# A change to a kernel

A Trainium2 kernel in raw Bass. Each change is traced through the code before it is run; then its result is given, and at the end why.

## The inputs

From the reference program:

~~~python
kernel_name = 'mk_gnn_preln_d2_gnn_r8_a70aa5'
~~~

The reference program's inputs, by name, type and shape:

~~~text
x: float32 [12500, 32]
src: int32 [200000]
dst: int32 [200000]
edge_attr_4: float32 [200000, 4]
node_vec1: float32 [12500, 1]
node_vec1_n2: float32 [12500, 1]
L1_gnn_W1: float32 [64, 64]
L1_gnn_b1: float32 [64]
L1_gnn_W2: float32 [64, 128]
L1_gnn_b2: float32 [128]
L1_gnn_W3: float32 [128, 64]
L1_gnn_b3: float32 [64]
L1_gnn_W4: float32 [64, 32]
L1_gnn_b4: float32 [32]
~~~

## The kernel

This version passes the check below. Parts that the changes do not touch are left out, as marked.

~~~python
from contextlib import ExitStack
import concourse.bass as bass
from concourse import mybir
ALU = mybir.AluOpType
ACT = mybir.ActivationFunctionType
AX = mybir.AxisListType
F32 = mybir.dt.float32
BF16 = mybir.dt.bfloat16
I32 = mybir.dt.int32
I16 = mybir.dt.int16
F32R = mybir.dt.float32r
P = 128
N = 12500
E = 200000
D = 32
H = 64
H2 = 2 * H
NP = 125
NT = N // NP
WIN = P
SUB = 4
GE = SUB * P
RING = 8
DEEP = 4
LEAD = 7
NG = -(-E // (GE * RING)) * RING
NIT = NG // RING
NSUB = NG * SUB
PADE = NSUB * P - E
NBLK = -(-NSUB // P)
LASTQ = NSUB - (NBLK - 1) * P
REALQ = (E - (NBLK - 1) * P * P) // P
REALR = E - (NBLK - 1) * P * P - REALQ * P
GB = P // SUB
EPS = 1e-5
CUTS = [0, 8, 20, 40, 60, 80, 92, NT]
NC = len(CUTS) - 1
CT = max(b - a for a, b in zip(CUTS, CUTS[1:]))
TC = 512 // (2 * H)
STAGES = 2
PW = 2
HTS = 4
OT = 512 // D
NOUT = -(-NT // OT)
def slot(u, lag):
    return (u - lag) % RING
class Turn:
    def __init__(self, number, i, earlier):
        self.number = number
        self.group = i * RING
        self.before = earlier + i
    def valid(self, u, lag):
        return self.number is None or 0 <= RING * self.number + u - lag < NG
def run_steps(eng, step, head, tail, sweep):
    earlier = sweep * NIT
    for u in range(RING - head, RING):
        step(Turn(-1, -1, earlier), u)
    for u in range(RING):
        step(Turn(0, 0, earlier), u)
    with eng.Fori(1, NIT - 1) as i:
        for u in range(RING):
            step(Turn(None, i, earlier), u)
    for u in range(RING):
        step(Turn(NIT - 1, NIT - 1, earlier), u)
    for u in range(tail):
        step(Turn(NIT, NIT, earlier), u)
def wait_slot(eng, sems, i, u, lag, unit=1):
    r = len(sems)
    c = (u - lag) // r + 1
    if i.number is not None and i.number * (RING // r) + c <= 0:
        return
    eng.wait_ge(sems[(u - lag) % r], (i.before * (RING // r) + c) * unit)
def build(nc, x, src, dst, nv1, nv2, W1, b1, W2, b2, W3, b3, W4, b4, out):
    ctx = ExitStack()
    with ctx:
        def sb(name, shape, dt=F32):
            return ctx.enter_context(nc.sbuf_tensor(name, shape, dt))
        def sem(name):
            return ctx.enter_context(nc.semaphore(name))
        def ring(name, n=DEEP):
            return [sem(f"{name}{u}") for u in range(n)]
        wtab = nc.dram_tensor("wtab", [N, 2 * D], F32).ap()
        qtab = nc.dram_tensor("qtab", [N, H], F32).ap()
        ptab = nc.dram_tensor("ptab", [N + WIN, H], F32).ap()
        gmin_d = nc.dram_tensor("gmin_d", [NBLK * GB], F32).ap()
        gmax_d = nc.dram_tensor("gmax_d", [NBLK * GB], F32).ap()
        rel_d = nc.dram_tensor("rel_d", [NSUB, P], I16).ap()
        xs = sb("xs", [NP, NT, D])
        tmp = sb("tmp", [NP, NT, D])
        sq = sb("sq", [NP, NT, D])
# ... lines 91 to 101 left out
        ident = sb("ident", [P, P])
        identr = sb("identr", [P, P], F32R)
# ... lines 104 to 108 left out
        ones3 = sb("ones3", [3, P], BF16)
        dstT = sb("dstT", [P, NSUB])
        srcT = sb("srcT", [P, NSUB], I32)
# ... lines 112 to 114 left out
        base0 = sb("base0", [P, NG])
        gtop = sb("gtop", [P, NG])
        base_f = sb("base_f", [P, NG])
        base_i = sb("base_i", [P, NG], I32)
        base_row = sb("base_row", [P, NBLK])
        span = sb("span", [P, 1])
        span_i = sb("span_i", [P, 1], I32)
        idx = sb("idx", [P, RING, SUB], I32)
        BW = NBLK * P
        raw = sb("raw", [P, max(2 * BW + BW // 2, STAGES * 2 * CT * H)])
        dst_r, src_r = (raw[:, k * BW:(k + 1) * BW].rearrange("p (b e) -> p b e", e=P) for k in range(2))
# ... lines 126 to 129 left out
        S = sb("S", [P, DEEP, SUB, WIN], F32R)
        relb = sb("relb", [P, DEEP, GE], I16)
        RW = 2 * H + 2
# ... lines 133 to 137 left out
        ST = ST.rearrange("p (r e) -> p r e", r=DEEP)
        psplit = psplit.rearrange("p (r c) -> p r c", r=2)
        h3 = h3.rearrange("p (r k c) -> p r k c", r=2, k=SUB)
        split = l1buf[0:NP, 0:NT * 2 * D].rearrange("p (t c d) -> p t c d", t=NT, c=2)
# ... lines 142 to 146 left out
        w1a = sb("w1a", [P, H])
        w1b = sb("w1b", [P, H])
        wpq = sb("wpq", [P, PW, 2 * H])
        wpq_hi = sb("wpq_hi", [P, PW, 2 * H], F32R)
        wpq_lo = sb("wpq_lo", [P, PW, 2 * H], F32R)
# ... lines 152 to 155 left out
        brow = sb("brow", [3, H])
        bpart = sb("bpart", [3, 3, H], BF16)
        bmask = sb("bmask", [3, 3, H])
        b3s = sb("b3s", [3, SUB, H], BF16)
        w4s = sb("w4s", [P, D])
        b4b = sb("b4b", [NP, D])
        hT = sb("hT", [P, HTS, NP], F32R)
        bank = [ctx.enter_context(nc.psum_tensor(f"bank{n}", [P, 512], F32)) for n in range(8)]
        x_in, dst_in, src_in, w_in = sem("x_in"), sem("dst_in"), sem("src_in"), sem("w_in")
        const = sem("const")
        pool = sem("pool")
        rel_ready = sem("rel_ready")
        dve = sem("dve")
        rmm_T, idx_T = sem("rmm_T"), sem("idx_T")
        g_out, g_in, rel_out = sem("g_out"), sem("g_in"), sem("rel_out")
        wtab_out, z_out = sem("wtab_out"), sem("z_out")
        agg_mm, x1_ready, centred, squared, var_ready, std_ready, normed, h_ready = (
            sem(n) for n in ("agg_mm", "x1_ready", "centred", "squared", "var_ready", "std_ready", "normed",
                             "h_ready"))
        w_ready, w_hi, w_lo, h_hi = sem("w_ready"), sem("w_hi"), sem("w_lo"), sem("h_hi")
        hT_mm, hT_ready, tab_mm, tab_ready = (sem(n) for n in ("hT_mm", "hT_ready", "tab_mm", "tab_ready"))
        acc_zero, res_ready, out_mm, fin, out_s = (
            sem(n) for n in ("acc_zero", "res_ready", "out_mm", "fin", "out_s"))
        stage_out = [sem(f"stage_out{n}") for n in range(STAGES)]
        go = [sem("go0"), sem("go1")]
# ... lines 181 to 189 left out
        act1, act2, hi3, lo3 = ring("act1_"), ring("act2_"), ring("hi3_"), ring("lo3_")
        def bc(ap, n):
            return ap.unsqueeze(2).to_broadcast([ap.shape[0], ap.shape[1], n])
        def part(ap, half):
            return ap[:, half * H:half * H + H + 2]
        def chunk(c):
            return slice(CUTS[c], CUTS[c + 1])
        at = {}
        xd = x.rearrange("(p t) d -> p t d", t=NT)
        od = out.rearrange("(p t) d -> p t d", t=NT)
        accn = acc[:, 0:N].rearrange("f (p t) -> f t p", t=NT)
        NPE = NP + NP % 2
        SPLIT = NP // 16 * 16
        PARTS = [(0, SPLIT), (SPLIT, NP)]
        per = 512 // P
        NTB = -(-NBLK // per)
        last = NBLK - 1
        def stored(r):
            return len(range(r, NC, STAGES)) * 64
        def nsweeps(eng):
            return eng.value_load(span_i[0:1, 0:1], min_val=1, max_val=-(-N // WIN))
        block = ctx.enter_context(nc.Block())
        @block.vector
        def _(v):
            n = [0]
            def link(ins):
                n[0] += 1
                ins.then_inc(dve, 1)
            def settle():
                v.wait_ge(dve, n[0])
            def centre(l, c):
                k = chunk(c)
                link(nc.vector.tensor_reduce(mu[:, k], xs[:, k, :], AX.X, ALU.add))
                settle()
                link(nc.vector.tensor_scalar(mu[:, k], mu[:, k], 1.0 / D, None, ALU.mult))
                settle()
                nc.vector.tensor_tensor(tmp[:, k, :], xs[:, k, :], bc(mu[:, k], D), ALU.subtract)\
                    .then_inc(centred, 1)
            def variance(l, c):
                v.wait_ge(squared, l * NC + c + 1)
                nc.vector.tensor_reduce(var[:, chunk(c)], sq[:, chunk(c), :], AX.X, ALU.add)\
                    .then_inc(var_ready, 1)
            def normalise(l, c):
                k = chunk(c)
                v.wait_ge(std_ready, l * NC + c + 1)
                link(nc.vector.reciprocal(rstd[:, k], std[:, k]))
                settle()
                nc.vector.tensor_tensor(tmp[:, k, :], tmp[:, k, :], bc(rstd[:, k], D), ALU.mult)\
                    .then_inc(normed, 1)
            def sweep_start(l, s):
                nc.vector.tensor_tensor(relT[:, :].rearrange("p (g k) -> p g k", k=SUB),
                                        dstT[:, :].rearrange("p (g k) -> p g k", k=SUB),
                                        bc(base_f[:, :], SUB), ALU.subtract).then_inc(windows[l], 1)
                nc.vector.tensor_scalar(base_i[:, :], base_f[:, :], float(N), None, ALU.min)\
                    .then_inc(windows[l], 1)
                v.wait_ge(windows[l], s * 6 + 2)
                c = E // P
                nc.vector.memset(relT[:, c + 1:NSUB], -1.0).then_inc(windows[l], 1)
                nc.vector.memset(relT[E - c * P:P, c:c + 1], -1.0).then_inc(windows[l], 1)
                v.wait_ge(windows[l], s * 6 + 4)
                v.sem_inc(go[l], 1)
            def sweep_end(l, s):
                for sm in added[l]:
                    v.wait_ge(sm, (s + 1) * (NG // DEEP))
                nc.vector.tensor_scalar(base_f[:, :], base_f[:, :], float(WIN), None, ALU.add)\
                    .then_inc(windows[l], 1)
                nc.vector.tensor_scalar(negid[:, :], negid[:, :], float(-WIN), None, ALU.add)\
                    .then_inc(windows[l], 1)
                v.wait_ge(windows[l], s * 6 + 6)
            def copy_index(l, i, u):
                if i.valid(u, -LEAD):
                    k = slot(u, -LEAD)
                    wait_slot(v, gathered[l], i, u, RING - LEAD, 16 * SUB)
                    g = i.group + u + LEAD
                    nc.vector.tensor_copy(idx[:, k, :], srcT[:, bass.ds(g * SUB, SUB)])\
                        .then_inc(idx_ready[l][k % DEEP], 1)
            def build_S(l, i, u, lag):
                if i.valid(u, lag):
                    s = slot(u, lag) % DEEP
                    wait_slot(v, sums[l], i, u, DEEP + lag)
                    g = i.group + u - lag
                    nc.vector.tensor_tensor(
                        S[:, s, :, :], iota_f[:, :].unsqueeze(1).to_broadcast([P, SUB, WIN]),
                        bc(relT[:, bass.ds(g * SUB, SUB)], WIN), ALU.is_equal).then_inc(s_built[l][s], 1)
            def add_sums(l, rows, banks, i, u, lag):
                if not i.valid(u, lag):
                    return
                base = v.value_load(base_i[0:1, bass.ds(i.group + u - lag, 1)], min_val=0, max_val=N)
                wait_slot(v, sums[l], i, u, lag)
                wait_slot(v, added[l], i, u, lag + 1)
                s = slot(u, lag)
                nc.vector.tensor_tensor(acc[0:rows, bass.ds(base, WIN)], acc[0:rows, bass.ds(base, WIN)],
                                        banks[s % 2][0:rows, 0:WIN], ALU.add).then_inc(added[l][s % DEEP], 1)
            v.wait_ge(const, 2)
            link(nc.vector.tensor_copy(iota_f[:, :], iota_i[:, :]))
            link(nc.vector.tensor_copy(negid[:, :], negid_i[:, :]))
            link(nc.vector.memset(epsc[:, :], EPS))
            link(nc.vector.memset(rmm[:, :, :], 0.0))
            link(nc.vector.memset(zrow[:, :], 0.0))
            at["zeros"] = n[0]
            settle()
            v.wait_ge(dst_in, 16 * 5)
            link(nc.vector.tensor_copy(dst_r[:, 0:last, :], dst_i[:, 0:last, :]))
            link(nc.vector.tensor_copy(dst_r[0:LASTQ, last, :], dst_i[0:LASTQ, last, :]))
            at["dst_r"] = n[0]
            settle()
            for m, op in enumerate((ALU.min, ALU.max)):
                link(nc.vector.tensor_reduce(rmm[:, m, 0:last], dst_r[:, 0:last, :], AX.X, op))
                link(nc.vector.tensor_reduce(rmm[0:LASTQ, m, last:NBLK], dst_r[0:LASTQ, last:NBLK, :], AX.X, op))
            at["rmm"] = n[0]
            v.wait_ge(src_in, 16 * 5)
            link(nc.vector.tensor_copy(src_r[:, 0:last, :], src_i[:, 0:last, :]))
            link(nc.vector.tensor_copy(src_r[0:LASTQ, last, :], src_i[0:LASTQ, last, :]))
            at["src_r"] = n[0]
            v.wait_ge(rmm_T, 1)
            for m, op in enumerate((ALU.min, ALU.max)):
                link(nc.vector.tensor_reduce(
                    gmm[:, m, :], bank[m][0:NBLK, 0:P].rearrange("b (g k) -> b g k", k=SUB), AX.X, op))
            at["gmm"] = n[0]
            v.wait_ge(x_in, 16 * 6)
            for c in range(NC + 3):
                if c < NC:
                    centre(0, c)
                if 0 <= c - 1 < NC:
                    variance(0, c - 1)
                if 0 <= c - 2 < NC:
                    k = chunk(c - 2)
                    normalise(0, c - 2)
                    v.wait_ge(normed, c - 1)
                    nc.vector.scalar_tensor_tensor(sq[:, k, :], tmp[:, k, :], 0.0, bc(n1[:, k], D),
                                                   ALU.max, ALU.mult).then_inc(w_ready, 1)
                if c >= 3:
                    k = chunk(c - 3)
                    v.wait_ge(w_hi, c - 2)
                    nc.vector.tensor_tensor(split[:, k, 1, :], sq[:, k, :], split[:, k, 0, :], ALU.subtract)\
                        .then_inc(w_lo, 1)
            v.wait_ge(g_in, 16 * 6)
            link(nc.vector.tensor_tensor(gtop[:, :], gtop[:, :], base0[:, :], ALU.subtract))
            link(nc.vector.tensor_copy(base_f[:, :], base0[:, :]))
            settle()
            link(nc.vector.tensor_reduce(span[:, :], gtop[:, :], AX.X, ALU.max))
            settle()
            link(nc.vector.tensor_copy(span_i[:, :], span[:, :]))
            settle()
            link(nc.vector.tensor_scalar(span_i[:, :], span_i[:, :], WIN.bit_length() - 1, None,
                                         ALU.arith_shift_right))
            settle()
            link(nc.vector.tensor_scalar(span_i[:, :], span_i[:, :], 1, None, ALU.add))
            settle()
            at["span"] = n[0]
            for k in range(NTB):
                a, b = k * 512, min((k + 1) * 512, NSUB)
                v.wait_ge(idx_T, 1 + k)
                link(nc.vector.tensor_copy(srcT[:, a:b], bank[2 + k % 2][:, 0:b - a]))
                at[("srcT", k)] = n[0]
            for k in range(NTB):
                a, b = k * 512, min((k + 1) * 512, NSUB)
                v.wait_ge(idx_T, 1 + NTB + k)
                link(nc.vector.tensor_copy(dstT[:, a:b], bank[2 + k % 2][:, 0:b - a]))
                at[("dstT", k)] = n[0]
            link(nc.vector.memset(ones3[:, :], 1.0))
            settle()
            def step0(i, u):
                copy_index(0, i, u)
                build_S(0, i, u, 0)
                add_sums(0, 2 * D + 1, [bank[0], bank[1]], i, u, 2)
            v.wait_ge(acc_zero, 1)
            with v.Fori(0, nsweeps(v)) as s:
                sweep_start(0, s)
                run_steps(v, step0, LEAD, 2, s)
                sweep_end(0, s)
            v.sem_inc(done[0], 1)
            link(nc.vector.tensor_copy(base_f[:, :], base0[:, :]))
            link(nc.vector.tensor_copy(negid[:, :], negid_i[:, :]))
            v.wait_ge(w_in, 16 * 16)
            v.wait_ge(const, 4)
            for k in range(P // D):
                r = slice(k * D, (k + 1) * D)
                link(nc.vector.tensor_tensor(wpq[r, k // 2, 0:H], w1a[r, :], w1b[r, :], ALU.subtract))
                link(nc.vector.tensor_copy(wpq[r, k // 2, H:2 * H], w1b[r, :]))
            settle()
            link(nc.vector.tensor_copy(wpq_hi[:, :, :], wpq[:, :, :]))
            settle()
            link(nc.vector.tensor_tensor(wpq_lo[:, :, :], wpq[:, :, :], wpq_hi[:, :, :], ALU.subtract))
            for k in range(3):
                link(nc.vector.tensor_copy(bpart[:, k, :], brow[:, :]))
                settle()
                if k < 2:
                    link(nc.vector.tensor_tensor(brow[:, :], brow[:, :], bpart[:, k, :], ALU.subtract))
                    settle()
            link(nc.vector.tensor_tensor(bmask[:, :, :], bpart[:, :, :], bc(ident[0:3, 0:3], H), ALU.mult))
            for k in range(1, 3):
                settle()
                link(nc.vector.tensor_tensor(bmask[:, 0, :], bmask[:, 0, :], bmask[:, k, :], ALU.add))
            settle()
            link(nc.vector.tensor_copy(b3s[:, :, :], bmask[:, 0:1, :].to_broadcast([3, SUB, H])))
            at["weights"] = n[0]
            v.wait_ge(wtab_out, 16 * 2 * NC)
            def gain(c):
                for m in range(CUTS[c] // TC, CUTS[c + 1] // TC):
                    k = slice(m * TC, (m + 1) * TC)
                    o = bank[m % 2][0:NP, 0:TC * (2 * D + 1)].rearrange("p (t d) -> p t d", d=2 * D + 1)
                    v.wait_ge(agg_mm, m + 1)
                    link(nc.vector.tensor_tensor(tmp[:, k, :], o[:, :, 0:D], bc(n2[:, k], D), ALU.mult))
                    link(nc.vector.tensor_tensor(sq[:, k, :], o[:, :, D:2 * D], bc(n2[:, k], D), ALU.mult))
                    link(nc.vector.tensor_copy(deg[:, k], o[:, :, 2 * D]))
                    at[("agg", m)] = n[0]
                settle()
                link(nc.vector.tensor_tensor(tmp[:, chunk(c), :], tmp[:, chunk(c), :], sq[:, chunk(c), :], ALU.add))
                settle()
                link(nc.vector.tensor_tensor(xs[:, chunk(c), :], xs[:, chunk(c), :], tmp[:, chunk(c), :], ALU.add))
                settle()
            def h_lo(c):
                v.wait_ge(h_hi, c + 1)
                nc.vector.scalar_tensor_tensor(split[:, chunk(c), 1, :], tmp[:, chunk(c), :], 0.0,
                                               split[:, chunk(c), 0, :], ALU.max, ALU.subtract).then_inc(h_ready, 1)
            for c in range(NC + 3):
                if c < NC:
# ... lines 408 to 415 left out
                if c == NC:
# ... lines 417 to 423 left out
                    link(nc.vector.tensor_tensor(xs[:, :, :], xs[:, :, :], sq[:, :, :], ALU.add))
            v.wait_ge(hT_mm, NT // PW)
            link(nc.vector.memset(qsplit[:, :, :, 2 * H:RW].bitcast(F32), 0.0))
            link(nc.vector.memset(psplit[:, :, 2 * H:RW].bitcast(F32), 0.0))
            def step1(i, u):
                copy_index(1, i, u)
                if i.valid(u, 1):
                    s = slot(u, 1)
                    wait_slot(v, hi1, i, u, 1, 2)
                    nc.vector.tensor_tensor(psplit[:, s % 2, H:2 * H], pwin[:, s % DEEP, :], psplit[:, s % 2, 0:H],
                                            ALU.subtract).then_inc(lo1[s % DEEP], 1)
                    nc.vector.tensor_tensor(qsplit[:, s % 2, :, H:2 * H], qrow[:, s, :, :],
                                            qsplit[:, s % 2, :, 0:H], ALU.subtract).then_inc(lo1[s % DEEP], 1)
                add_sums(1, P, [bank[6], bank[7]], i, u, 8)
                if i.valid(u, 0):
                    wait_slot(v, rel_in, i, u, 0, 16)
                    wait_slot(v, pre1, i, u, DEEP)
                    nc.vector.tensor_scalar(ST[:, u % DEEP, :], relb[:, u % DEEP, :], negid[:, 0:1], None,
                                            ALU.is_equal).then_inc(st_built[u % DEEP], 1)
                build_S(1, i, u, 4)
                if i.valid(u, 6):
                    s = slot(u, 6)
                    wait_slot(v, hi3, i, u, 6)
                    nc.vector.scalar_tensor_tensor(
                        h3[:, s % 2, :, H:2 * H], bank[4 + s % 2][:, 0:SUB * H].rearrange("p (k f) -> p k f", f=H),
                        0.0, h3[:, s % 2, :, 0:H], ALU.max, ALU.subtract).then_inc(lo3[s % DEEP], 1)
            v.wait_ge(acc_zero, 2)
            with v.Fori(0, nsweeps(v)) as s:
                sweep_start(1, s)
# ... lines 453 to 455 left out
            for m in range(NOUT):
# ... lines 457 to 459 left out
                link(nc.vector.tensor_tensor(tmp[:, k, :],
                                             bank[m][0:NP, 0:w * D].rearrange("p (t d) -> p t d", d=D),
                                             bc(rdeg[:, k], D), ALU.mult))
                settle()
                nc.vector.tensor_tensor(sq[:, k, :], tmp[:, k, :], xs[:, k, :], ALU.add).then_inc(fin, 1)
        @block.tensor
        def _(t):
            t.wait_ge(const, 3)
            t.wait_ge(dve, at["rmm"])
            for m in range(2):
                ins = nc.tensor.transpose(bank[m][0:NBLK, 0:P], rmm[:, m, :], ident[:, :])
            ins.then_inc(rmm_T, 1)
            for which, rows, other in (("srcT", src_r, None), ("dstT", dst_r, "srcT")):
                t.wait_ge(dve, at["src_r"])
                for k in range(NTB):
                    prev = (which, k - 2) if k >= 2 else ((other, NTB - 2 + k) if other else None)
                    if prev:
                        t.wait_ge(dve, at[prev])
                    for b in range(k * per, min((k + 1) * per, NBLK)):
                        q = P if b < last else LASTQ
                        c = (b - k * per) * P
                        ins = nc.tensor.transpose(bank[2 + k % 2][:, c:c + q], rows[0:q, b, :], ident[0:q, 0:q])
                    ins.then_inc(idx_T, 1)
            def step0(i, u):
                if not i.valid(u, 0):
                    return
                wait_slot(t, s_built[0], i, u, 0)
                wait_slot(t, gathered[0], i, u, 0, 16 * SUB)
                wait_slot(t, added[0], i, u, 2)
                for k in range(SUB):
                    ins = nc.tensor.matmul(bank[u % 2][0:2 * D + 2, 0:WIN], wrow[:, u, k, :], S[:, u % DEEP, k, :],
                                           start=(k == 0), stop=(k == SUB - 1))
                ins.then_inc(sums[0][u % DEEP], 1)
            with t.Fori(0, nsweeps(t)) as s:
                t.wait_ge(go[0], s + 1)
                run_steps(t, step0, 0, 0, s)
            t.wait_ge(done[0], 1)
            def aggregate(c):
                for m in range(CUTS[c] // TC, CUTS[c + 1] // TC):
                    if m >= 2:
                        t.wait_ge(dve, at[("agg", m - 2)])
                    for j in range(TC):
                        ins = nc.tensor.transpose(bank[m % 2][0:NP, j * (2 * D + 1):(j + 1) * (2 * D + 1)],
                                                  accn[0:2 * D + 1, m * TC + j, :],
                                                  ident[0:2 * D + 1, 0:2 * D + 1])
                    ins.then_inc(agg_mm, 1)
            def tables(c):
                t.wait_ge(h_ready, c + 1)
                for m in range(CUTS[c] // PW, CUTS[c + 1] // PW):
                    if m >= 2:
                        t.wait_ge(hT_ready, m - 1)
                    nc.tensor.matmul(bank[2 + m % 2][:, 0:NPE],
                                     split[:, PW * m:PW * (m + 1), :, :].rearrange("p a b c -> p (a b c)"),
                                     identr[0:NP, 0:NPE], start=True, stop=True).then_inc(hT_mm, 1)
                    if m >= 2:
                        products(m - 2)
            def products(j):
                t.wait_ge(hT_ready, j + 1)
                b = j * PW // TC
                if b >= 4:
                    t.wait_ge(tab_ready, b - 3)
                w = PW * 2 * H
                k = j * PW % TC // PW * w
                for first, w_ in ((True, wpq_hi), (False, wpq_lo)):
                    ins = nc.tensor.matmul(bank[4 + b % 4][0:NP, k:k + w], hT[:, j % HTS, :],
                                           w_[:, :, :].rearrange("p a b -> p (a b)"),
                                           start=first, stop=not first)
                ins.then_inc(tab_mm, 1)
            t.wait_ge(dve, at["weights"])
            for c in range(NC + 3):
                if c < NC:
                    aggregate(c)
                if c >= 3:
                    tables(c - 3)
            products(NT // PW - 2)
            products(NT // PW - 1)
            def step1(i, u):
                s1, s2, s3, s4 = (slot(u, lag) for lag in (1, 3, 5, 7))
                def own(half):
                    if i.valid(u, 1):
                        nc.tensor.matmul(bank[s1 % 2][0:H + 2, :], part(psplit[:, s1 % 2, :], half),
                                         ST[:, s1 % DEEP, :], start=(half == 0), stop=False)
                def neighbours(k):
                    if i.valid(u, 1):
                        for half in range(2):
                            ins = nc.tensor.matmul(bank[s1 % 2][0:H + 2, k * P:(k + 1) * P],
                                                   part(qsplit[:, s1 % 2, k, :], half), identr[:, :],
                                                   start=False, stop=(k == SUB - 1 and half == 1))
                        if k == SUB - 1:
                            ins.then_inc(pre1[s1 % DEEP], 1)
                def second():
                    if i.valid(u, 3):
                        wait_slot(t, act1, i, u, 3)
                        wait_slot(t, act2, i, u, 5)
                        nc.tensor.matmul(bank[2 + s2 % 2][:, :], w2s[:, :], h1[:, s2 % 2, :],
                                         start=True, stop=True).then_inc(pre2[s2 % DEEP], 1)
                def third(k):
                    if i.valid(u, 5):
                        ins = nc.tensor.matmul(bank[4 + s3 % 2][:, k * H:(k + 1) * H],
                                               h2[:, s3 % 2, k * P:(k + 1) * P], w3s[:, :],
                                               start=False, stop=(k == SUB - 1))
                        if k == SUB - 1:
                            ins.then_inc(pre3[s3 % DEEP], 1)
                def add_up(k):
                    if i.valid(u, 7):
                        ins = nc.tensor.matmul(bank[6 + s4 % 2][:, 0:WIN], h3[:, s4 % 2, k, :],
                                               S[:, s4 % DEEP, k, :], start=(k == 0), stop=(k == SUB - 1))
                        if k == SUB - 1:
                            ins.then_inc(sums[1][s4 % DEEP], 1)
                if i.valid(u, 5):
                    wait_slot(t, act2, i, u, 5)
# ... lines 571 to 600 left out
            for m in range(NOUT):
                for c in range(m * OT, min((m + 1) * OT, NT)):
                    ins = nc.tensor.matmul(bank[m][0:NP, (c - m * OT) * D:(c - m * OT + 1) * D],
                                           accn[:, c, :], w4s[:, :], start=True, stop=True)
                ins.then_inc(out_mm, 1)
        @block.scalar
        def _(a):
            def square(l, c):
                a.wait_ge(centred, l * NC + c + 1)
                nc.scalar.activation(sq[:, chunk(c), :], tmp[:, chunk(c), :], ACT.Square).then_inc(squared, 1)
            def root(l, c):
                a.wait_ge(var_ready, l * NC + c + 1)
                nc.scalar.activation(std[:, chunk(c)], var[:, chunk(c)], ACT.Sqrt, bias=epsc[0:NP, :],
                                     scale=1.0 / D).then_inc(std_ready, 1)
            for k in range(P // D):
                a.dma_start(w1a[k * D:(k + 1) * D, :], W1[0:D, :]).then_inc(w_in, 16)
                a.dma_start(w1b[k * D:(k + 1) * D, :], W1[D:2 * D, :]).then_inc(w_in, 16)
            a.dma_start(w2s[:, :], W2).then_inc(w_in, 16)
            for k in range(2):
                a.dma_start(w4s[k * H:(k + 1) * H, :], W4).then_inc(w_in, 16)
            a.dma_start(b2c[:, :], b2.unsqueeze(1)).then_inc(w_in, 16)
            a.dma_start(w3s[:, :], W3).then_inc(w_in, 16)
            a.dma_start(b1c[:, :], b1.unsqueeze(1)).then_inc(w_in, 16)
            a.dma_start(brow[:, :], b3.unsqueeze(0).to_broadcast([3, H])).then_inc(w_in, 16)
            a.dma_start(b4b[:, :], b4.unsqueeze(0).to_broadcast([NP, D])).then_inc(w_in, 16)
            for c in range(NC + 2):
                if c < NC:
                    square(0, c)
                if 0 <= c - 1 < NC:
                    root(0, c - 1)
                if c >= 2:
                    a.wait_ge(w_ready, c - 1)
                    nc.scalar.activation(split[:, chunk(c - 2), 0, :], sq[:, chunk(c - 2), :], ACT.Copy)\
                        .then_inc(w_hi, 1)
            a.wait_ge(g_in, 16 * 6)
            for b in range(NBLK):
                q = P if b < last else LASTQ
                nc.scalar.activation(rel_r[0:q, b, :], dst_r[0:q, b, :], ACT.Identity,
                                     bias=base_row[0:q, b:b + 1], scale=-1.0).then_inc(rel_ready, 1)
            def tables_out(c):
                def finish(b):
                    a.wait_ge(tab_mm, (b + 1) * TC // PW)
                    if c >= STAGES:
                        a.wait_ge(stage_out[c % STAGES], c // STAGES * 64)
                    k = b * TC - CUTS[c]
                    nc.scalar.activation(stage[:, c % STAGES, :, k:k + TC, :],
                                         bank[4 + b % 4][0:NP, :].rearrange("p (t c h) -> p c t h", t=TC, c=2),
                                         ACT.Copy).then_inc(tab_ready, 1)
                for b in range(CUTS[c] // TC, CUTS[c + 1] // TC):
                    for m in range(b * TC // PW, (b + 1) * TC // PW):
                        a.wait_ge(hT_mm, m + 1)
                        if m >= HTS:
                            a.wait_ge(tab_mm, m - HTS + 1)
                        nc.scalar.activation(hT[:, m % HTS, :], bank[2 + m % 2][:, 0:NP], ACT.Copy)\
                            .then_inc(hT_ready, 1)
                    if b > CUTS[c] // TC:
                        finish(b - 1)
                finish(CUTS[c + 1] // TC - 1)
            a.wait_ge(rel_out, 32)
            for c in range(NC + 3):
# ... lines 661 to 664 left out
                if 0 <= c - 2 < NC:
                    a.wait_ge(normed, NC + c - 1)
                    nc.scalar.activation(split[:, chunk(c - 2), 0, :], tmp[:, chunk(c - 2), :], ACT.Relu)\
                        .then_inc(h_hi, 1)
                if c >= 3:
                    tables_out(c - 3)
            def step1(i, u):
                if i.valid(u, 0):
                    wait_slot(a, pre1, i, u, 2)
                    wait_slot(a, pwin_in, i, u, 0, 16)
                    nc.scalar.activation(psplit[:, u % 2, 0:H], pwin[:, u % DEEP, :], ACT.Copy)\
                        .then_inc(hi1[u % DEEP], 1)
                    wait_slot(a, gathered[1], i, u, 0, 16 * SUB)
                    nc.scalar.activation(qsplit[:, u % 2, :, 0:H], qrow[:, u, :, :], ACT.Copy)\
                        .then_inc(hi1[u % DEEP], 1)
                if i.valid(u, 2):
                    s = slot(u, 2)
                    wait_slot(a, pre1, i, u, 2)
                    wait_slot(a, pre2, i, u, 4)
                    nc.scalar.activation(h1[:, s % 2, :], bank[s % 2][0:H, :], ACT.Relu, bias=b1c[:, 0:1])\
                        .then_inc(act1[s % DEEP], 1)
                if i.valid(u, 4):
                    s = slot(u, 4)
                    wait_slot(a, pre2, i, u, 4)
                    wait_slot(a, pre3, i, u, 6)
                    nc.scalar.activation(h2[:, s % 2, :], bank[2 + s % 2][:, :], ACT.Relu, bias=b2c[:, 0:1])\
                        .then_inc(act2[s % DEEP], 1)
                if i.valid(u, 6):
                    s = slot(u, 6)
                    wait_slot(a, pre3, i, u, 6)
                    wait_slot(a, sums[1], i, u, 8)
                    nc.scalar.activation(h3[:, s % 2, :, 0:H],
                                         bank[4 + s % 2][:, 0:SUB * H].rearrange("p (k f) -> p k f", f=H),
                                         ACT.Relu).then_inc(hi3[s % DEEP], 1)
# ... lines 699 to 702 left out
        def _(g):
            n = [0]
            def link(ins):
                n[0] += 1
                ins.then_inc(pool, 1)
            def settle():
                g.wait_ge(pool, n[0])
            nc.gpsimd.iota(iota_i[:, :], pattern=[[1, P]], base=0, channel_multiplier=0).then_inc(const, 1)
            nc.gpsimd.iota(negid_i[:, :], pattern=[[0, 1]], base=0, channel_multiplier=-1).then_inc(const, 1)
            link(nc.gpsimd.memset(ident[:, :], 0.0))
            settle()
            link(nc.gpsimd.affine_select(out=ident[:, :], in_=ident[:, :], compare_op=ALU.not_equal, fill=1.0,
                                         base=0, pattern=[[-1, P]], channel_multiplier=1))
            settle()
            nc.gpsimd.tensor_copy(identr[:, :], ident[:, :]).then_inc(const, 1)
            link(nc.gpsimd.memset(wrow[:, :, :, 2 * D + 1:2 * D + 2].bitcast(F32), 0.0))
            link(nc.gpsimd.memset(wrow[:, :, :, 2 * D:2 * D + 1].bitcast(F32), 1.0))
            settle()
            nc.gpsimd.memset(acc[0:2 * D + 1, :], 0.0).then_inc(acc_zero, 1)
            nc.gpsimd.memset(wpq[:, :, :], 0.0).then_inc(const, 1)
            def gathers(l, table, rows, stored, total):
                def step(i, u):
                    wait_slot(g, idx_ready[l], i, u, 0)
                    wait_slot(g, sums[0] if l == 0 else lo1, i, u, RING, 1 + l)
                    g.sem_inc(opened[l], 1)
                    g.wait_ge(stored, total)
                    for k in range(SUB):
                        nc.gpsimd.indirect_dma_start(
                            out=rows[:, u, k, :], out_offset=None, in_=table,
                            in_offset=bass.IndirectOffsetOnAxis(ap=idx[:, u, k:k + 1], axis=0))\
                            .then_inc(gathered[l][u], 16)
                return step
            g.wait_ge(dve, at["span"])
            with g.Fori(0, nsweeps(g)) as s:
                g.wait_ge(go[0], s + 1)
                run_steps(g, gathers(0, wtab, wrow[:, :, :, 0:2 * D].bitcast(F32), wtab_out, 16 * 2 * NC), 0, 0, s)
            g.wait_ge(agg_mm, NT // TC)
            nc.gpsimd.memset(acc[:, :], 0.0).then_inc(acc_zero, 1)
            for r, sm in enumerate(stage_out):
                g.wait_ge(sm, stored(r))
# ... lines 743 to 746 left out
        def _(y):
# ... lines 748 to 760 left out
            for a, b in PARTS:
                y.dma_start(xs[a:b, :, :], xd[a:b, :, :]).then_inc(x_in, 16)
                y.dma_start(n1[a:b, :], nv1.rearrange("(p t) o -> p (t o)", t=NT)[a:b, :]).then_inc(x_in, 16)
                y.dma_start(n2[a:b, :], nv2.rearrange("(p t) o -> p (t o)", t=NT)[a:b, :]).then_inc(x_in, 16)
            y.wait_ge(dve, at["gmm"])
            y.dma_start(gmin_d.rearrange("(b g) -> b g", g=GB), gmm[:, 0, :]).then_inc(g_out, 16)
            y.dma_start(gmax_d.rearrange("(b g) -> b g", g=GB), gmm[:, 1, :]).then_inc(g_out, 16)
            y.wait_ge(g_out, 32)
            y.dma_start(base0[:, :], gmin_d[0:NG].unsqueeze(0).to_broadcast([P, NG])).then_inc(g_in, 16)
            y.dma_start(gtop[:, :], gmax_d[0:NG].unsqueeze(0).to_broadcast([P, NG])).then_inc(g_in, 16)
            for r in range(SUB):
                y.dma_start(base_row[r:P:SUB, :], gmin_d.rearrange("(b g) -> g b", g=GB),
                            allow_slow_non_contiguous=True).then_inc(g_in, 16)
            wd = wtab.rearrange("(p t) (c d) -> p t c d", t=NT, c=2)
            for c in range(NC):
                y.wait_ge(w_lo, c + 1)
                for a, b in PARTS:
                    y.dma_start(wd[a:b, chunk(c), :, :], split[a:b, chunk(c), :, :].bitcast(F32)).then_inc(wtab_out, 16)
            y.dma_start(ptab[N:N + WIN, :], zrow[:, :]).then_inc(z_out, 16)
            y.wait_ge(rel_ready, NBLK)
            y.dma_start(rel_d[0:last * P, :].rearrange("(b q) e -> q b e", q=P), rel_r[:, 0:last, :])\
                .then_inc(rel_out, 16)
            y.dma_start(rel_d[last * P:NSUB, :], rel_r[0:LASTQ, last, :]).then_inc(rel_out, 16)
            tables = [tab.rearrange("(p t) h -> p t h", t=NT) for tab in (ptab[0:N, :], qtab)]
            for c in range(NC):
                y.wait_ge(tab_ready, CUTS[c + 1] // TC)
                for a, b in PARTS:
                    for k, table in enumerate(tables):
# ... lines 789 to 795 left out
            def step1(i, u):
                g = i.group + u
                wait_slot(y, st_built, i, u, DEEP)
                y.dma_start(relb[:, u % DEEP, :], relg[bass.ds(g, 1), :].to_broadcast([P, GE]))\
                    .then_inc(rel_in[u % DEEP], 16)
                base = y.value_load(base_i[0:1, bass.ds(g, 1)], min_val=0, max_val=N)
                wait_slot(y, lo1, i, u, DEEP, 2)
                y.dma_start(pwin[:, u % DEEP, :], ptab[bass.ds(base, WIN), :]).then_inc(pwin_in[u % DEEP], 16)
            with y.Fori(0, nsweeps(y)) as s:
                y.wait_ge(go[1], s + 1)
                run_steps(y, step1, 0, 0, s)
            y.wait_ge(fin, NOUT)
            for a, b in PARTS:
                y.dma_start(od[a:b, :, :], sq[a:b, :, :]).then_inc(out_s, 16)
            y.wait_ge(out_s, 32)
_INS = ["x", "src", "dst", "node_vec1", "node_vec1_n2", "L1_gnn_W1", "L1_gnn_b1", "L1_gnn_W2", "L1_gnn_b2",
        "L1_gnn_W3", "L1_gnn_b3", "L1_gnn_W4", "L1_gnn_b4"]
def kernel(**inputs):
# ... lines 814 to 819 left out
    for name in _INS:
        a = _np.ascontiguousarray(inputs[name])
        arrays[f"in_{name}_dram"] = a
        args.append(nc.dram_tensor(f"in_{name}_dram", a.shape, _mybir.dt.from_np(a.dtype), kind="ExternalInput").ap())
    args.append(nc.dram_tensor("out_dram", (N, D), _mybir.dt.float32, kind="ExternalOutput").ap())
# ... lines 825 to 828 left out
~~~

## The check

Each version is built for the chip and then run in the instruction-level simulator with its race detector on. The run must end, and the outputs must be finite and agree with the reference within bounds. A version can fail by a data race, a semaphore race, a deadlock, NaN or inf, wrong values, a read of memory that it has not written, or a refusal by the build. The simulator fills memory that was never written with NaN and refuses most reads of bytes that still belong to an earlier tile.

## Change 1, to the kernel above

~~~diff
--- before.py
+++ after.py
@@ -39,6 +39,7 @@
 TC = 512 // (2 * H)
 STAGES = 2
 PW = 2
+WINDOWS_AT = 4
 HTS = 4
 OT = 512 // D
 NOUT = -(-NT // OT)
@@ -165,8 +166,9 @@
         const = sem("const")
         pool = sem("pool")
         rel_ready = sem("rel_ready")
+        weights = sem("weights")
         dve = sem("dve")
-        rmm_T, idx_T = sem("rmm_T"), sem("idx_T")
+        rmm_T, idx_T, dstT_ready = sem("rmm_T"), sem("idx_T"), sem("dstT_ready")
         g_out, g_in, rel_out = sem("g_out"), sem("g_in"), sem("rel_out")
         wtab_out, z_out = sem("wtab_out"), sem("z_out")
         agg_mm, x1_ready, centred, squared, var_ready, std_ready, normed, h_ready = (
@@ -286,6 +288,7 @@
             link(nc.vector.memset(epsc[:, :], EPS))
             link(nc.vector.memset(rmm[:, :, :], 0.0))
             link(nc.vector.memset(zrow[:, :], 0.0))
+            link(nc.vector.memset(ones3[:, :], 1.0))
             at["zeros"] = n[0]
             settle()
             v.wait_ge(dst_in, 16 * 5)
@@ -306,8 +309,13 @@
                 link(nc.vector.tensor_reduce(
                     gmm[:, m, :], bank[m][0:NBLK, 0:P].rearrange("b (g k) -> b g k", k=SUB), AX.X, op))
             at["gmm"] = n[0]
+            for k in range(NTB):
+                a, b = k * 512, min((k + 1) * 512, NSUB)
+                v.wait_ge(idx_T, 1 + k)
+                link(nc.vector.tensor_copy(srcT[:, a:b], bank[2 + k][:, 0:b - a]))
+                at[("srcT", k)] = n[0]
             v.wait_ge(x_in, 16 * 6)
-            for c in range(NC + 3):
+            for c in range(NC + 2):
                 if c < NC:
                     centre(0, c)
                 if 0 <= c - 1 < NC:
@@ -318,42 +326,27 @@
                     v.wait_ge(normed, c - 1)
                     nc.vector.scalar_tensor_tensor(sq[:, k, :], tmp[:, k, :], 0.0, bc(n1[:, k], D),
                                                    ALU.max, ALU.mult).then_inc(w_ready, 1)
-                if c >= 3:
-                    k = chunk(c - 3)
-                    v.wait_ge(w_hi, c - 2)
-                    nc.vector.tensor_tensor(split[:, k, 1, :], sq[:, k, :], split[:, k, 0, :], ALU.subtract)\
-                        .then_inc(w_lo, 1)
-            v.wait_ge(g_in, 16 * 6)
-            link(nc.vector.tensor_tensor(gtop[:, :], gtop[:, :], base0[:, :], ALU.subtract))
-            link(nc.vector.tensor_copy(base_f[:, :], base0[:, :]))
-            settle()
-            link(nc.vector.tensor_reduce(span[:, :], gtop[:, :], AX.X, ALU.max))
-            settle()
-            link(nc.vector.tensor_copy(span_i[:, :], span[:, :]))
-            settle()
-            link(nc.vector.tensor_scalar(span_i[:, :], span_i[:, :], WIN.bit_length() - 1, None,
-                                         ALU.arith_shift_right))
-            settle()
-            link(nc.vector.tensor_scalar(span_i[:, :], span_i[:, :], 1, None, ALU.add))
-            settle()
-            at["span"] = n[0]
-            for k in range(NTB):
-                a, b = k * 512, min((k + 1) * 512, NSUB)
-                v.wait_ge(idx_T, 1 + k)
-                link(nc.vector.tensor_copy(srcT[:, a:b], bank[2 + k % 2][:, 0:b - a]))
-                at[("srcT", k)] = n[0]
-            for k in range(NTB):
-                a, b = k * 512, min((k + 1) * 512, NSUB)
-                v.wait_ge(idx_T, 1 + NTB + k)
-                link(nc.vector.tensor_copy(dstT[:, a:b], bank[2 + k % 2][:, 0:b - a]))
-                at[("dstT", k)] = n[0]
-            link(nc.vector.memset(ones3[:, :], 1.0))
-            settle()
+                if c == WINDOWS_AT:
+                    v.wait_ge(g_in, 16 * 6)
+                    link(nc.vector.tensor_tensor(gtop[:, :], gtop[:, :], base0[:, :], ALU.subtract))
+                    link(nc.vector.tensor_copy(base_f[:, :], base0[:, :]))
+                    settle()
+                    link(nc.vector.tensor_reduce(span[:, :], gtop[:, :], AX.X, ALU.max))
+                    settle()
+                    link(nc.vector.tensor_copy(span_i[:, :], span[:, :]))
+                    settle()
+                    link(nc.vector.tensor_scalar(span_i[:, :], span_i[:, :], WIN.bit_length() - 1, None,
+                                                 ALU.arith_shift_right))
+                    settle()
+                    link(nc.vector.tensor_scalar(span_i[:, :], span_i[:, :], 1, None, ALU.add))
+                    settle()
+                    at["span"] = n[0]
             def step0(i, u):
                 copy_index(0, i, u)
                 build_S(0, i, u, 0)
                 add_sums(0, 2 * D + 1, [bank[0], bank[1]], i, u, 2)
             v.wait_ge(acc_zero, 1)
+            v.wait_ge(dstT_ready, NTB)
             with v.Fori(0, nsweeps(v)) as s:
                 sweep_start(0, s)
                 run_steps(v, step0, LEAD, 2, s)
@@ -361,29 +354,6 @@
             v.sem_inc(done[0], 1)
             link(nc.vector.tensor_copy(base_f[:, :], base0[:, :]))
             link(nc.vector.tensor_copy(negid[:, :], negid_i[:, :]))
-            v.wait_ge(w_in, 16 * 16)
-            v.wait_ge(const, 4)
-            for k in range(P // D):
-                r = slice(k * D, (k + 1) * D)
-                link(nc.vector.tensor_tensor(wpq[r, k // 2, 0:H], w1a[r, :], w1b[r, :], ALU.subtract))
-                link(nc.vector.tensor_copy(wpq[r, k // 2, H:2 * H], w1b[r, :]))
-            settle()
-            link(nc.vector.tensor_copy(wpq_hi[:, :, :], wpq[:, :, :]))
-            settle()
-            link(nc.vector.tensor_tensor(wpq_lo[:, :, :], wpq[:, :, :], wpq_hi[:, :, :], ALU.subtract))
-            for k in range(3):
-                link(nc.vector.tensor_copy(bpart[:, k, :], brow[:, :]))
-                settle()
-                if k < 2:
-                    link(nc.vector.tensor_tensor(brow[:, :], brow[:, :], bpart[:, k, :], ALU.subtract))
-                    settle()
-            link(nc.vector.tensor_tensor(bmask[:, :, :], bpart[:, :, :], bc(ident[0:3, 0:3], H), ALU.mult))
-            for k in range(1, 3):
-                settle()
-                link(nc.vector.tensor_tensor(bmask[:, 0, :], bmask[:, 0, :], bmask[:, k, :], ALU.add))
-            settle()
-            link(nc.vector.tensor_copy(b3s[:, :, :], bmask[:, 0:1, :].to_broadcast([3, SUB, H])))
-            at["weights"] = n[0]
             v.wait_ge(wtab_out, 16 * 2 * NC)
             def gain(c):
                 for m in range(CUTS[c] // TC, CUTS[c + 1] // TC):
@@ -469,16 +439,16 @@
             for m in range(2):
                 ins = nc.tensor.transpose(bank[m][0:NBLK, 0:P], rmm[:, m, :], ident[:, :])
             ins.then_inc(rmm_T, 1)
-            for which, rows, other in (("srcT", src_r, None), ("dstT", dst_r, "srcT")):
+            for which, rows in (("srcT", src_r), ("dstT", dst_r)):
                 t.wait_ge(dve, at["src_r"])
                 for k in range(NTB):
-                    prev = (which, k - 2) if k >= 2 else ((other, NTB - 2 + k) if other else None)
-                    if prev:
-                        t.wait_ge(dve, at[prev])
+                    nth = k + (NTB if which == "dstT" else 0)
+                    if nth >= 6:
+                        t.wait_ge(dve, at[("srcT", nth - 6)])
                     for b in range(k * per, min((k + 1) * per, NBLK)):
                         q = P if b < last else LASTQ
                         c = (b - k * per) * P
-                        ins = nc.tensor.transpose(bank[2 + k % 2][:, c:c + q], rows[0:q, b, :], ident[0:q, 0:q])
+                        ins = nc.tensor.transpose(bank[2 + nth % 6][:, c:c + q], rows[0:q, b, :], ident[0:q, 0:q])
                     ins.then_inc(idx_T, 1)
             def step0(i, u):
                 if not i.valid(u, 0):
@@ -490,29 +460,25 @@
                     ins = nc.tensor.matmul(bank[u % 2][0:2 * D + 2, 0:WIN], wrow[:, u, k, :], S[:, u % DEEP, k, :],
                                            start=(k == 0), stop=(k == SUB - 1))
                 ins.then_inc(sums[0][u % DEEP], 1)
+            t.wait_ge(dve, at["span"])
             with t.Fori(0, nsweeps(t)) as s:
                 t.wait_ge(go[0], s + 1)
                 run_steps(t, step0, 0, 0, s)
             t.wait_ge(done[0], 1)
-            def aggregate(c):
-                for m in range(CUTS[c] // TC, CUTS[c + 1] // TC):
-                    if m >= 2:
-                        t.wait_ge(dve, at[("agg", m - 2)])
-                    for j in range(TC):
-                        ins = nc.tensor.transpose(bank[m % 2][0:NP, j * (2 * D + 1):(j + 1) * (2 * D + 1)],
-                                                  accn[0:2 * D + 1, m * TC + j, :],
-                                                  ident[0:2 * D + 1, 0:2 * D + 1])
-                    ins.then_inc(agg_mm, 1)
-            def tables(c):
-                t.wait_ge(h_ready, c + 1)
-                for m in range(CUTS[c] // PW, CUTS[c + 1] // PW):
-                    if m >= 2:
-                        t.wait_ge(hT_ready, m - 1)
-                    nc.tensor.matmul(bank[2 + m % 2][:, 0:NPE],
-                                     split[:, PW * m:PW * (m + 1), :, :].rearrange("p a b c -> p (a b c)"),
-                                     identr[0:NP, 0:NPE], start=True, stop=True).then_inc(hT_mm, 1)
-                    if m >= 2:
-                        products(m - 2)
+            def aggregate(m):
+                if m >= 2:
+                    t.wait_ge(dve, at[("agg", m - 2)])
+                for j in range(TC):
+                    ins = nc.tensor.transpose(bank[m % 2][0:NP, j * (2 * D + 1):(j + 1) * (2 * D + 1)],
+                                              accn[0:2 * D + 1, m * TC + j, :],
+                                              ident[0:2 * D + 1, 0:2 * D + 1])
+                ins.then_inc(agg_mm, 1)
+            def turn(m):
+                if m >= 2:
+                    t.wait_ge(hT_ready, m - 1)
+                nc.tensor.matmul(bank[2 + m % 2][:, 0:NPE],
+                                 split[:, PW * m:PW * (m + 1), :, :].rearrange("p a b c -> p (a b c)"),
+                                 identr[0:NP, 0:NPE], start=True, stop=True).then_inc(hT_mm, 1)
             def products(j):
                 t.wait_ge(hT_ready, j + 1)
                 b = j * PW // TC
@@ -525,12 +491,23 @@
                                            w_[:, :, :].rearrange("p a b -> p (a b)"),
                                            start=first, stop=not first)
                 ins.then_inc(tab_mm, 1)
-            t.wait_ge(dve, at["weights"])
-            for c in range(NC + 3):
-                if c < NC:
-                    aggregate(c)
-                if c >= 3:
-                    tables(c - 3)
+            ahead = CUTS[4] // TC
+            for m in range(ahead):
+                aggregate(m)
+            t.wait_ge(weights, 1)
+            for c in range(NC):
+                t.wait_ge(h_ready, c + 1)
+                rows = range(CUTS[c] // TC, CUTS[c + 1] // TC)
+                more = range(ahead, CUTS[min(c + 5, NC)] // TC)
+                ahead = more.stop
+                for k in range(max(len(rows), len(more))):
+                    if k < len(more):
+                        aggregate(more[k])
+                    if k < len(rows):
+                        for m in range(rows[k] * TC // PW, (rows[k] + 1) * TC // PW):
+                            turn(m)
+                            if m >= 2:
+                                products(m - 2)
             products(NT // PW - 2)
             products(NT // PW - 1)
             def step1(i, u):
@@ -623,6 +600,11 @@
             a.dma_start(b1c[:, :], b1.unsqueeze(1)).then_inc(w_in, 16)
             a.dma_start(brow[:, :], b3.unsqueeze(0).to_broadcast([3, H])).then_inc(w_in, 16)
             a.dma_start(b4b[:, :], b4.unsqueeze(0).to_broadcast([NP, D])).then_inc(w_in, 16)
+            for k in range(NTB):
+                a_, b_ = k * 512, min((k + 1) * 512, NSUB)
+                a.wait_ge(idx_T, 1 + NTB + k)
+                nc.scalar.activation(dstT[:, a_:b_], bank[2 + (NTB + k) % 6][:, 0:b_ - a_], ACT.Copy)\
+                    .then_inc(dstT_ready, 1)
             for c in range(NC + 2):
                 if c < NC:
                     square(0, c)
@@ -718,8 +700,42 @@
             link(nc.gpsimd.memset(wrow[:, :, :, 2 * D + 1:2 * D + 2].bitcast(F32), 0.0))
             link(nc.gpsimd.memset(wrow[:, :, :, 2 * D:2 * D + 1].bitcast(F32), 1.0))
             settle()
+            link(nc.gpsimd.memset(wpq[:, :, :], 0.0))
+            settle()
             nc.gpsimd.memset(acc[0:2 * D + 1, :], 0.0).then_inc(acc_zero, 1)
-            nc.gpsimd.memset(wpq[:, :, :], 0.0).then_inc(const, 1)
+            g.wait_ge(w_in, 16 * 16)
+            g.wait_ge(acc_zero, 1)
+            for k in range(P // D):
+                r = slice(k * D, (k + 1) * D)
+                link(nc.gpsimd.tensor_tensor(wpq[r, k // 2, 0:H], w1a[r, :], w1b[r, :], ALU.subtract))
+                settle()
+                link(nc.gpsimd.tensor_copy(wpq[r, k // 2, H:2 * H], w1b[r, :]))
+                settle()
+            link(nc.gpsimd.tensor_copy(wpq_hi[:, :, :], wpq[:, :, :]))
+            settle()
+            link(nc.gpsimd.tensor_tensor(wpq_lo[:, :, :], wpq[:, :, :], wpq_hi[:, :, :], ALU.subtract))
+            settle()
+            for k in range(3):
+                link(nc.gpsimd.tensor_copy(bpart[:, k, :], brow[:, :]))
+                settle()
+                if k < 2:
+                    link(nc.gpsimd.tensor_tensor(brow[:, :], brow[:, :], bpart[:, k, :], ALU.subtract))
+                    settle()
+            link(nc.gpsimd.tensor_tensor(bmask[:, :, :], bpart[:, :, :], bc(ident[0:3, 0:3], H), ALU.mult))
+            settle()
+            for k in range(1, 3):
+                link(nc.gpsimd.tensor_tensor(bmask[:, 0, :], bmask[:, 0, :], bmask[:, k, :], ALU.add))
+                settle()
+            nc.gpsimd.tensor_copy(b3s[:, :, :], bmask[:, 0:1, :].to_broadcast([3, SUB, H])).then_inc(weights, 1)
+            for c in range(NC):
+                k = chunk(c)
+                g.wait_ge(w_hi, c + 1)
+                if c == 0:
+                    g.wait_ge(weights, 1)
+                else:
+                    g.wait_ge(w_lo, c)
+                nc.gpsimd.tensor_tensor(split[:, k, 1, :], sq[:, k, :], split[:, k, 0, :], ALU.subtract)\
+                    .then_inc(w_lo, 1)
             def gathers(l, table, rows, stored, total):
                 def step(i, u):
                     wait_slot(g, idx_ready[l], i, u, 0)
~~~

### Trace

1. Diff, in order.
 - `WINDOWS_AT = 4`, new semaphores `weights` and `dstT_ready`.
 - Vector: the `ones3` memset moves early. The `srcT` copies move before the x chunks and read `bank[2 + k]`. The loop shrinks to `NC + 2`, dropping the `w_lo` subtract. Span work sits at c == 4. `dstT` copies leave, `dstT_ready` is awaited, and the weights block leaves with its waits on `w_in` and `const` 4.
 - Tensor: index transposes rotate over six banks, `at["span"]` is awaited before the loop, and aggregate/turn/products are interleaved per bank group.
 - Scalar: writes `dstT` from PSUM.
 - GpSimd: does the `wpq` memset, the weights preparation, and the low halves of `split`.

2. Sizes. NG = 49 * 8 = 392, NSUB = 1568, NBLK = 13, LASTQ = 32, NTB = 4, NT = 100, TC = 4. CUTS // TC gives 0, 2, 5, 10, 15, 20, 23, 25.

3. Do writer and reader agree on the index banks? Tensor nth 0..3 (`srcT`) uses banks 2, 3, 4, 5, and vector reads `bank[2 + k]`, the same four. nth 4..7 (`dstT`) uses 6, 7, 2, 3. Scalar reads `bank[2 + (NTB + k) % 6]`, which is 6, 7, 2, 3 for k = 0..3. The last trip holds 1568 - 1536 = 32 columns, and the transpose writes q = 32.

4. Reuse of banks 2 and 3: nth 6 waits on `at[("srcT", 0)]`, nth 7 on `("srcT", 1)`, the linked vector reads of exactly those banks. Scalar waits `idx_T` 5..8, incremented by the last transpose of each group; the Trainium skill (TensorE page) states that matmuls complete in program order. While scalar reads bank 6, tensor may write 7, 2 or 3, and vector reads no bank above 5, so neither shares bank 6 with it. The `at` values exist when tensor is traced, since the vector block comes first.

5. Who orders later PSUM writes behind scalar's `dstT` reads? Banks 2, 3, 6, 7 are next written after `t.wait_ge(done[0], 1)`. Vector increments `done[0]` after `v.wait_ge(dstT_ready, NTB)`, count 4. That also orders `dstT` before `sweep_start`. Banks 0 and 1 are read for `gmm` and rewritten in step0 after `go[0]`.

6. `nsweeps(t)` reads `span_i`. The old cover was the `srcT`/`dstT` waits; the new line `t.wait_ge(dve, at["span"])` replaces it. GpSimd keeps its own span wait. Sync's printed loop follows `tab_ready`. Scalar's loop line is left out, but `normed` waits for layer 1 precede it, and vector is past span by then. `ones3` has an increment smaller than `at["span"]`, so tensor is covered. The final settle at span also covers `srcT` for `copy_index` and `base_f`.

7. Prologue liveness. Scalar now blocks on `idx_T` 8 before squaring. Tensor needs `const` 3, `rmm`, `src_r` and two `srcT` copies, all before vector's first `centre(0, 0)`. At c == 4 vector waits `g_in`; sync issues those after `at["gmm"]`, already passed, before any `w_lo` wait. No cycle. Vector no longer waits on `w_hi` at all.

8. GpSimd weights. `w_in` is 8 + 1 + 2 + 5 = 16 DMAs, awaited at 16 * 16. `wpq` is zeroed, linked and settled. Every following instruction is linked and settled, which answers the skill's GPSIMD warning that consecutive Pool instructions are no barrier between cores. `b3s` increments `weights`; tensor waits it before any product or `b3s` use. `const` now ends at 3; the printed waits are 2 and 3, so none is starved. Operands are all SBUF, so no PSUM access by Pool. Slices start at 0, 32, 64, 96. Copying fp32 into F32R is already done by this engine for `identr`; whether its rounding equals the vector one is not stated by the skill. The hi/lo split stays self-correcting if it rounds at all.

9. GpSimd low halves. `g.wait_ge(w_hi, c + 1)` follows scalar's copy, itself behind `w_ready`, so `sq` and `split` hi are both written. Sync waits `w_lo` c + 1, and each increment waits the previous one. The next writers of `sq` and `split` come after vector's `wtab_out` wait at 16 * 2 * NC, behind all seven `w_lo`. That chain also contains GpSimd's `w_in` wait, so the bias `b4b`, used in left-out vector lines, is loaded. `zrow` for the `ptab` DMA is behind `at["gmm"]`.

10. Could GpSimd stall the span wait or the reverse? Vector reaches c == 4 without needing `w_lo` or `weights`. GpSimd's `w_hi` comes from scalar, fed by vector. Then gathers wait `go[0]`, whose needs (`acc_zero`, `dstT_ready`, windows) do not include gathers. The chain is acyclic.

11. Removed settles in the weights block covered `base_f` and `negid` resets. They are linked, and `gain(0)` calls `settle()` with the larger count well before `sweep_start(1)`.

12. Table loop first trips. `ahead` = 15, so m = 0..14 run first; vector's gains 0..3 need exactly those. `h_lo(0)` belongs to a partly unprinted loop; the scalar counterpart and NC + 3 trips suggest trip 3, after `gain(3)`. Then `h_ready` 1 arrives. Tensor c = 0: `more` 15..19, `rows` 0, 1. aggregate(17) waits agg 15, produced in `gain(4)`, which vector reaches without `tables_out`. c = 1 waits `h_ready` 2; `more` is 20..22, and aggregate(22) waits agg 20 in `gain(5)`, reachable since trip 4 is finished. c = 2: `more` 23, 24. c = 3..6: empty ranges.

13. Scalar inside `tables_out(0)`: finish(1) wants `tab_mm` 4, from products(3) at turn 5 in chunk 1. That needs `h_ready` 2, whose square, root and relu were issued by scalar before `tables_out(0)`. Middle: turn 9 waits `hT_ready` 8, which scalar gives before finish(3) asks for `tab_mm` 8. `tables_out(1)` ends on products(9) at turn 11 in chunk 2, fed the same way. Last: 50 turns, 48 + 2 products; `hT_mm` 50 is met.

14. Banks in this phase: aggregates 0, 1 guarded by agg m - 2; turns 2, 3 guarded by `hT_ready` m - 1; products 4..7 guarded by `tab_ready` b - 3. `acc` is cleared only after `agg_mm` 25. aggregate order stays ascending, so `agg_mm` counts match m.

15. Weighing. No fault was followed to a failure. The riskiest new access is scalar's read of banks 2 and 3 for `dstT`, closed by `a.wait_ge(idx_T, 1 + NTB + k)` together with tensor's `srcT` wait and vector's `dstT_ready` wait. Residual doubt lies in mixed-dtype GpSimd operands and in left-out lines. The forecast is a pass.

Verdict before the run: it passes the check (chance of passing: 86 in 100).

### Result

The version passed the check.

## Why change 1 passed

A near version read memory that it had not written, or went out of bounds:

~~~text
RuntimeError: Attempt to read data for sbuf tensor span_i (id: 39) accessed memory that's uninitialized
~~~

From that version to this one:

~~~diff
--- before.py
+++ after.py
@@ -461,4 +461,5 @@
                                            start=(k == 0), stop=(k == SUB - 1))
                 ins.then_inc(sums[0][u % DEEP], 1)
+            t.wait_ge(dve, at["span"])
             with t.Fori(0, nsweeps(t)) as s:
                 t.wait_ge(go[0], s + 1)
@@ -701,15 +702,18 @@
             settle()
             link(nc.gpsimd.memset(wpq[:, :, :], 0.0))
+            settle()
             nc.gpsimd.memset(acc[0:2 * D + 1, :], 0.0).then_inc(acc_zero, 1)
             g.wait_ge(w_in, 16 * 16)
-            settle()
+            g.wait_ge(acc_zero, 1)
             for k in range(P // D):
                 r = slice(k * D, (k + 1) * D)
                 link(nc.gpsimd.tensor_tensor(wpq[r, k // 2, 0:H], w1a[r, :], w1b[r, :], ALU.subtract))
+                settle()
                 link(nc.gpsimd.tensor_copy(wpq[r, k // 2, H:2 * H], w1b[r, :]))
-            settle()
+                settle()
             link(nc.gpsimd.tensor_copy(wpq_hi[:, :, :], wpq[:, :, :]))
             settle()
             link(nc.gpsimd.tensor_tensor(wpq_lo[:, :, :], wpq[:, :, :], wpq_hi[:, :, :], ALU.subtract))
+            settle()
             for k in range(3):
                 link(nc.gpsimd.tensor_copy(bpart[:, k, :], brow[:, :]))
@@ -719,12 +723,16 @@
                     settle()
             link(nc.gpsimd.tensor_tensor(bmask[:, :, :], bpart[:, :, :], bc(ident[0:3, 0:3], H), ALU.mult))
+            settle()
             for k in range(1, 3):
-                settle()
                 link(nc.gpsimd.tensor_tensor(bmask[:, 0, :], bmask[:, 0, :], bmask[:, k, :], ALU.add))
-            settle()
+                settle()
             nc.gpsimd.tensor_copy(b3s[:, :, :], bmask[:, 0:1, :].to_broadcast([3, SUB, H])).then_inc(weights, 1)
             for c in range(NC):
                 k = chunk(c)
                 g.wait_ge(w_hi, c + 1)
+                if c == 0:
+                    g.wait_ge(weights, 1)
+                else:
+                    g.wait_ge(w_lo, c)
                 nc.gpsimd.tensor_tensor(split[:, k, 1, :], sq[:, k, :], split[:, k, 0, :], ALU.subtract)\
                     .then_inc(w_lo, 1)
~~~

For `span_i` the version holds because `nsweeps(t)` loads it only after `t.wait_ge(dve, at["span"])`. Before the change, tensor was covered indirectly. Its `dstT` transposes waited on `at[(other, NTB - 2 + k)]`, and vector made those `srcT` copies after the span work. Change 1 moves the `srcT` copies ahead of the x chunks, and the remaining tensor wait, on `at[("srcT", nth - 6)]`, reaches only copies 0 and 1. These now come before the span work at `c == WINDOWS_AT`, so they prove nothing about `span_i`.

The near version lacks the new wait on tensor, and its message names `span_i` as uninitialized. The message does not name the reading engine. Tensor is likely, since the added line is the only differing one that guards that tensor, and GpSimd already has `g.wait_ge(dve, at["span"])`. The rule comes from the code and the message: a value load on an engine other than its writer's needs a wait, direct or through other engines, that is met only after the writer has finished.

The other moves are also ordered. Scalar's `dstT` reads match tensor's banks 6, 7, 2, 3, and vector awaits `dstT_ready` at 4 before `sweep_start`. In the printed lines, tensor, the gathers and the `w_lo` chain do share loops with the engines that they wait on, but no wait needs an increment that can come only after that same wait. What the near version would do on a chip is not run.

The trace in hindsight. The forecast was right. Step 6 decided it: it names the lost cover and quotes the tensor wait that replaces it, although step 15 ranked the `dstT` bank reads as riskier. Step 8 is false in "Every following instruction is linked and settled": the `acc` memset is awaited through `acc_zero`, and the `b3s` copy increments `weights`, awaited at `c == 0`. Both are still waited for. Step 12 placed `h_lo(0)` in trip 3 by a guess about left-out lines. Step 6 rests on more: scalar's `step1` is defined after the printed `normed` waits, so the loop that runs it follows them. Step 13's "fed the same way" skips that turn 10 also stands behind `aggregate(23)`, which waits for agg 21 of `gain(5)`; the pass shows that this interleaving ends in the simulator. It also settles the build's acceptance of the GpSimd operands.

To carry over. When a change moves copies whose count another engine waits on, check which later reads, such as a loop bound's value load, that wait had covered through the writer's program order, and whether a direct wait replaces it.
